# A change to a kernel

A Trainium2 kernel in Tile. Each change is traced through the code before it is run; then its result is given, and at the end why.

## The inputs

From the reference program:

~~~python
kernel_name = 'mk_gnn_ffn_d2_gnn_r8_2711c7'
~~~

The reference program's inputs, by name, type and shape:

~~~text
x: float32 [12500, 256]
src: int32 [212500]
dst: int32 [212500]
L0_gnn_W: float32 [256, 256]
L0_gnn_att_src: float32 [4, 64]
L0_gnn_att_dst: float32 [4, 64]
L0_gnn_bias: float32 [256]
L0_ffn_Wr: float32 [256, 8]
L0_ffn_br: float32 [8]
L0_ffn_W1: float32 [8, 256, 256]
L0_ffn_b1: float32 [8, 256]
L0_ffn_g1: float32 [8, 256]
L0_ffn_be1: float32 [8, 256]
L0_ffn_m1: float32 [8, 256]
L0_ffn_v1: float32 [8, 256]
L0_ffn_W2: float32 [8, 256, 256]
L0_ffn_b2: float32 [8, 256]
L0_ffn_g2: float32 [8, 256]
L0_ffn_be2: float32 [8, 256]
L0_ffn_m2: float32 [8, 256]
L0_ffn_v2: float32 [8, 256]
L0_ffn_Wo: float32 [8, 256, 256]
L0_ffn_bo: float32 [8, 256]
L1_gnn_W: float32 [256, 256]
L1_gnn_att_src: float32 [8, 32]
L1_gnn_att_dst: float32 [8, 32]
L1_gnn_bias: float32 [256]
L1_gnn_gamma: float32 [256]
L1_gnn_beta: float32 [256]
L1_ffn_W_gat: float32 [256, 16]
L1_ffn_att_src: float32 [4, 4]
L1_ffn_att_dst: float32 [4, 4]
L1_ffn_b_gat: float32 [16]
L1_ffn_ln_gamma: float32 [16]
L1_ffn_ln_beta: float32 [16]
L1_ffn_W1: float32 [4, 256, 512]
L1_ffn_b1: float32 [4, 512]
L1_ffn_W2: float32 [4, 512, 256]
L1_ffn_b2: float32 [4, 256]
L1_ffn_edge_index: int32 [2, 131072]
~~~

## The kernel

This version passes the check below. Parts that the changes do not touch are left out, as marked.

~~~python
from contextlib import ExitStack
import concourse.bass as bass
import concourse.tile as tile
from concourse import mybir
from concourse.bass import ds
F32 = mybir.dt.float32
F32R = mybir.dt.float32r
BF16 = mybir.dt.bfloat16
I32 = mybir.dt.int32
AF = mybir.ActivationFunctionType
ALU = mybir.AluOpType
AX = mybir.AxisListType
PSUM = bass.MemoryType.PSUM
DRAM = bass.MemoryType.DRAM
N = 12500
D = 256
P = 128
NT = 125
NTILE = N // NT
NPAIR = NTILE // 2
E0 = 212500
R0, C0 = 125, 1700
EG = 131072
RG, CG = 128, 1024
T0 = 18
TG = 17
NTG = 66
NTH = 104
FP = 64
BP = 2560
NEG = -1.0e30
PADV = 255.0
SB0, SBG = 100, 128
def window(ap, dims):
    return bass.AP(ap.tensor, ap.offset, dims, runtime_checks=ap.runtime_checks)
class Graph:
    def __init__(self, H, W, T, E, blk, nblk):
        self.H, self.W, self.T, self.E = H, W, T, E
        self.C = W // H
        self.ROW = W + 2 * H
        self.blk, self.nblk = blk, nblk
        self.eps_den = None
def build(tc, d, out, stop=None, force_slow=False):
    with ExitStack() as ctx:
        _build(ctx, tc, tc.nc, d, out, stop, force_slow)
def _build(ctx, tc, nc, d, out, stop, force_slow):
    v, s, pe, gp, sy = nc.vector, nc.scalar, nc.tensor, nc.gpsimd, nc.sync
    s.preload_act_table_set("natural_log_exp_and_others")
    cp = ctx.enter_context(tc.tile_pool(name="const", bufs=1))
    dr = ctx.enter_context(tc.tile_pool(name="dram", bufs=1, space=DRAM))
    g0 = Graph(4, D, T0, E0, SB0, E0 // SB0)
    g1 = Graph(8, D, T0, E0, SB0, E0 // SB0)
    g2 = Graph(4, 16, TG, EG, SBG, EG // SBG)
    g0.tab = dr.tile([N, g0.ROW], F32, name="tab0")
    g1.tab = dr.tile([N, g1.ROW], F32, name="tab1")
    g2.tab = dr.tile([N, g2.ROW], F32, name="tab2")
    g0.srcp = g1.srcp = dr.tile([E0 + BP], I32, name="srcp0")
    g0.dlp = g1.dlp = dr.tile([FP + E0 + BP], BF16, name="dlp0")
    g2.srcp = dr.tile([EG + BP], I32, name="srcp2")
    g2.dlp = dr.tile([FP + EG + BP], BF16, name="dlp2")
    dst2 = dr.tile([EG + P], I32, name="dst2")
    dst0p = dr.tile([E0 + P], I32, name="dst0p")
    g0.dsti = g1.dsti = dst0p
    g2.dsti = dst2
    x2d = dr.tile([N, D], F32, name="x2d")
    x3d = dr.tile([N, D], F32, name="x3d")
    xt3d = dr.tile([NPAIR + 1, P, 2 * 2 * NT], F32, name="xt3d")
    bmm = dr.tile([2, 4096], F32, name="bmm")
    scd = dr.tile([2, 2048], F32, name="scd")
    ident = cp.tile([P, P], F32, name="ident")
    anti = cp.tile([P, P], F32, name="anti")
    identb = cp.tile([P, P], BF16, name="identb")
    antib = cp.tile([P, P], BF16, name="antib")
    iorow_i = cp.tile([P, P], I32, name="iorow_i")
    iocol_i = cp.tile([P, 1], I32, name="iocol_i")
    gp.iota(iorow_i, pattern=[[1, P]], base=0, channel_multiplier=0)
    gp.iota(iocol_i, pattern=[[1, 1]], base=0, channel_multiplier=1)
    iorow = cp.tile([P, P], F32, name="iorow")
    iocol = cp.tile([P, 2], F32, name="iocol")
# ... lines 80 to 83 left out
    rcol = cp.tile([P, 1], F32, name="rcol")
# ... lines 85 to 88 left out
    ones = cp.tile([P, 1], F32, name="ones")
    v.memset(ones, 1.0)
    thr = cp.tile([P, 2], F32, name="thr")
    v.tensor_scalar(thr[:, 0:1], iocol[:, 0:1], float(NT), None, ALU.mult)
    v.tensor_scalar(thr[:, 1:2], iocol[:, 0:1], float(NT), float(NT), ALU.mult, ALU.add)
    zeros = cp.tile([P, T0], F32, name="zeros")
    v.memset(zeros, 0.0)
    flag0 = cp.tile([1, 1], I32, name="flag0")
    g0.rpi = g1.rpi = cp.tile([1, NTH], I32, name="rpi0")
    def bcast(pool, name, ap, n, rows=NT):
        t = pool.tile([rows, n], F32, name=name)
        sy.dma_start(t, ap.partition_broadcast(rows))
        return t
    def attw(pool, g, name, w, asrc, adst):
        H, W = g.H, g.W
        wc = pool.tile([P, 2, g.ROW], F32, name=f"wc{name}")
        sy.dma_start(wc[:, :, 0:W], w.rearrange("(k p) c -> p k c", p=P))
        with tc.tile_pool(name=f"attw{name}", bufs=1) as tp:
            ab = tp.tile([P, 2, W], F32, name="ab")
            sy.dma_start(ab[:, 0, :], asrc.rearrange("h c -> (h c)").partition_broadcast(P))
            sy.dma_start(ab[:, 1, :], adst.rearrange("h c -> (h c)").partition_broadcast(P))
            for k in range(2):
                for q in range(2):
                    pr = tp.tile([P, W], F32, name=f"pr{k}{q}")
# ... lines 113 to 117 left out
    def pads(g, pp):
        pi = pp.tile([P, BP // P], I32, name="pi")
        pb = pp.tile([P, FP], BF16, name="pb")
        v.memset(pi, 0)
        v.memset(pb, PADV)
        sy.dma_start(g.srcp[ds(g.E, BP)].rearrange("(p f) -> p f", p=P), pi)
        sy.dma_start(g.dlp[ds(FP + g.E, BP)].rearrange("(p f) -> p f", p=P), pb[:, : BP // P])
        sy.dma_start(g.dlp[0:FP].rearrange("(o f) -> o f", o=1), pb[0:1, :])
        return pi
    def local_numbers(g, pp, df, rows, cols):
        q = pp.tile([rows, cols], F32, name="q")
        big = 1.5 * 2.0**23
        v.tensor_scalar(q, df, 1.0 / (2 * NT), -0.498, ALU.mult, ALU.add)
        v.tensor_scalar(q, q, big, None, ALU.add)
        v.tensor_scalar(q, q, big, None, ALU.subtract)
        dl = pp.tile([rows, cols], BF16, name="dl")
        v.scalar_tensor_tensor(dl, q, -2.0 * NT, df, ALU.mult, ALU.add)
        sy.dma_start(g.dlp[ds(FP, g.E)].rearrange("(p f) -> p f", f=cols), dl)
    def row_starts(g, pp, pps, df, rows, cols, nt, name):
        cmp = pp.tile([rows, NTH], F32, name="cmp")
        thrr = pp.tile([P, NTH], F32, name="thrr")
        v.tensor_scalar(thrr, iorow[:, :NTH], float(NT), None, ALU.mult)
        v.tensor_scalar(cmp, thrr[:rows], df[:, cols - 1 : cols], None, ALU.is_gt)
        pr = pps.tile([P, 512], F32, name="mm")
        pe.matmul(pr[:NTH, 0:1], cmp, ones[:rows], start=True, stop=True)
        rf = pp.tile([NTH, 1], F32, name="rf")
        v.tensor_scalar(rf, pr[:NTH, 0:1], float(rows - 1), None, ALU.min)
        ri = pp.tile([NTH, 1], I32, name="ri")
        v.tensor_copy(ri, rf)
        rowi = pp.tile([NTH, cols], I32, name="rowi")
# ... lines 148 to 150 left out
        rowf = pp.tile([NTH, cols], F32, name="rowf")
        v.tensor_copy(rowf, rowi)
        cnt = pp.tile([NTH, 1], F32, name="cnt")
        v.tensor_scalar(rowf, rowf, thr[:NTH, 0:1], 0.0, ALU.is_lt, ALU.add, accum_out=cnt)
        rpc = pp.tile([NTH, 1], F32, name="rpc")
        v.scalar_tensor_tensor(rpc, rf, float(cols), cnt, ALU.mult, ALU.add)
        pr2 = pps.tile([P, 512], F32, name="mm")
        pe.matmul(pr2[0:1, :NTH], rpc, ident[:NTH, :NTH], start=True, stop=True)
        rpr = pp.tile([1, NTH], F32, name="rpr")
# ... lines 160 to 163 left out
        df1 = pp.tile([1, NTH], F32, name="df1")
        v.tensor_tensor(df1[:, :nt], rpr[:, 1 : nt + 1], rpr[:, 0:nt], ALU.subtract)
        ok = pp.tile([1, 4], F32, name="ok")
        mx = pp.tile([1, 2], F32, name="mx")
        v.tensor_reduce(mx[:, 0:1], df1[:, :nt], AX.X, ALU.max)
        v.tensor_scalar(ok[:, 0:1], mx[:, 0:1], win, None, ALU.is_le)
        df2 = pp.tile([1, NTH], F32, name="df2")
# ... lines 171 to 175 left out
    with tc.tile_pool(name="pre0", bufs=1) as pp, tc.tile_pool(name="pre0p", bufs=1, space=PSUM) as pps:
# ... lines 177 to 180 left out
        di = pp.tile([R0, C0], I32, name="di")
        sy.dma_start(di, d["dst"].rearrange("(p f) -> p f", f=C0))
        nx = pp.tile([R0, 1], I32, name="nx")
        v.memset(nx, N)
        sy.dma_start(nx[0 : R0 - 1], d["dst"].rearrange("(p f) -> p f", f=C0)[1:R0, 0:1])
        df = pp.tile([R0, C0 + 1], F32, name="df")
# ... lines 187 to 189 left out
        vio = pp.tile([R0, C0], F32, name="vio")
        viof = pp.tile([R0, 1], F32, name="viof")
        v.tensor_tensor(vio, df[:, 0:C0], df[:, 1 : C0 + 1], ALU.is_gt)
        v.tensor_reduce(viof, vio, AX.X, ALU.add)
        vps = pps.tile([1, 1], F32, name="vps")
# ... lines 195 to 197 left out
        okm = pp.tile([1, 1], F32, name="okm")
# ... lines 199 to 202 left out
    flag2 = cp.tile([1, 1], I32, name="flag2")
    g2.rpi = cp.tile([1, NTH], I32, name="rpi2")
    def sort_steps(pp, pps):
        ei = d["L1_ffn_edge_index"]
        esrc = pp.tile([P, CG], I32, name="esrc")
        edst = pp.tile([P, CG], I32, name="edst")
        sy.dma_start(esrc, ei[0].rearrange("(p f) -> p f", f=CG))
        sy.dma_start(edst, ei[1].rearrange("(p f) -> p f", f=CG))
        ka = pp.tile([P, CG], F32, name="ka")
        kb = pp.tile([P, CG], F32, name="kb")
# ... lines 213 to 215 left out
        sgn = pp.tile([P, 8], F32, name="sgn")
        bit = pp.tile([P, 1], I32, name="bit")
# ... lines 218 to 220 left out
        sgx = pp.tile([P, 8], F32, name="sgx")
        v.tensor_tensor(sgx[:, 0:6], sgn[:, 0:6], sgn[:, 1:7], ALU.mult)
        v.tensor_scalar(sgx[:, 7:8], sgn[:, 0:1], -1.0, None, ALU.mult)
        cur = [ka, kb]
        def negate(view, sc=-1.0):
            v.tensor_scalar(view, view, sc, None, ALU.mult)
        def stage(j):
            a, b = cur
            av = a.rearrange("p (n two w) -> p n two w", two=2, w=1 << j)
            bv = b.rearrange("p (n two w) -> p n two w", two=2, w=1 << j)
            v.tensor_tensor(bv[:, :, 0, :], av[:, :, 0, :], av[:, :, 1, :], ALU.min)
            v.tensor_tensor(bv[:, :, 1, :], av[:, :, 0, :], av[:, :, 1, :], ALU.max)
            cur.reverse()
        def turn():
            a, b = cur
            for hlf in range(2):
                pt = pps.tile([P, 512], F32, name="mm")
                for q in range(4):
                    c = (hlf * 4 + q) * P
                    pe.transpose(pt[:, q * P : (q + 1) * P], a[:, c : c + P], ident)
                s.copy(b[:, hlf * 512 : (hlf + 1) * 512], pt)
            cur.reverse()
# ... lines 243 to 274 left out
        df = pp.tile([RG, CG], F32, name="df")
# ... lines 276 to 281 left out
        okm = pp.tile([1, 1], F32, name="okm")
# ... lines 283 to 286 left out
    def rstd_of(sp, var, eps, name):
        sh = list(var.shape)
        vp = sp.tile(sh, F32, name=f"vp{name}")
        v.tensor_scalar(vp, var, eps, None, ALU.add)
        y = sp.tile(sh, F32, name=f"ry{name}")
        s.activation(y, vp, AF.Ln)
        s.activation(y, y, AF.Exp, scale=-0.5)
        t = sp.tile(sh, F32, name=f"rt{name}")
# ... lines 295 to 302 left out
    def layernorm(sp, xt, name):
        n = xt.shape[0]
        st = sp.tile([n, 6], F32, name=f"bst{name}")
        v.bn_stats(st, xt)
        mv = sp.tile([n, 2], F32, name=f"bmv{name}")
        v.bn_aggr(mv, st)
        y = rstd_of(sp, mv[:, 1:2], 1e-5, name)
        xn = sp.tile([n, D], F32, name=f"xn{name}")
        v.tensor_scalar(xn, xt, mv[:, 0:1], y, ALU.subtract, ALU.mult)
        return xn
    def turned(pm, xn):
        pt = pm.tile([P, 2, NT], F32, name="mm")
        for k in range(2):
            pe.transpose(pt[:, k, :], xn[:, k * P : (k + 1) * P], ident[:NT, :NT])
        return pt
    def table(sp, pm, g, wc, xT, i):
        pt = pm.tile([P, 512], F32, name="mm")
        for k in range(2):
            pe.matmul(pt[:NT, : g.ROW], xT[:, k, :], wc[:, k, :], start=(k == 0), stop=(k == 1))
        row = sp.tile([NT, g.ROW], F32, name="row", bufs=1)
        s.copy(row, pt[:NT, : g.ROW])
        sy.dma_start(g.tab[ds(i * NT, NT), :], row)
    def load_own(sp, g, i, bufs=None, name="own"):
        own = sp.tile([NT, g.ROW], F32, name=name, bufs=bufs)
        sy.dma_start(own, g.tab[ds(i * NT, NT), :])
        return own
    class Edges:
        def __init__(self, c, g, nt, ch, ring, wide, pu=2):
            self.g, self.nt, self.ch, self.wide = g, nt, ch, wide
            self.w = c.enter_context(tc.tile_pool(name="fw", bufs=2))
            self.r = c.enter_context(tc.tile_pool(name="fr", bufs=ring))
            self.po = c.enter_context(tc.tile_pool(name="fpo", bufs=1, space=PSUM))
            self.pc = c.enter_context(tc.tile_pool(name="fpc", bufs=1, space=PSUM))
            self.pu = c.enter_context(tc.tile_pool(name="fpu", bufs=pu, space=PSUM))
            self.ph = c.enter_context(tc.tile_pool(name="fph", bufs=1, space=PSUM))
            k = c.enter_context(tc.tile_pool(name="fk", bufs=1))
            H, T = g.H, g.T
            self.Q = [k.tile([P, 2, H, T], F32, name=f"Q{q}") for q in range(2)]
            self.z = [k.tile([P, 3 * H], F32, name=f"z{q}") for q in range(2)]
            self.fz = [k.tile([P, 3 * H], BF16, name=f"fz{q}") for q in range(2)]
            self.S = [k.tile([2 * H, P + 1], F32, name=f"S{q}") for q in range(2)]
            for q in range(2):
                v.memset(self.Q[q], NEG)
                v.memset(self.z[q], 0.0)
                v.memset(self.fz[q], 0.0)
                v.memset(self.S[q], NEG)
            self.cols = [(t, min(ch, T - t)) for t in range(0, T, ch)]
            self.chunks = [(i, q) for i in range(nt) for q in range(len(self.cols))]
            self.next = 0
            self.m = {}
            for _ in range(ring):
                self.gather()
        def gather(self):
            if self.next == len(self.chunks):
                return
            i, q = self.chunks[self.next]
            self.next += 1
            if q == 0:
                self.m[i] = self.pre(i)
            m, g = self.m[i], self.g
            H, T, W = g.H, g.T, g.W
            t0, n = self.cols[q]
            R = self.r.tile([P, self.ch, g.ROW], F32, name="R")
            for t in range(n):
                gp.indirect_dma_start(
                    out=R[:, t, :], out_offset=None, in_=g.tab[:, :],
                    in_offset=bass.IndirectOffsetOnAxis(ap=m["idx"][:, t0 + t : t0 + t + 1], axis=0))
            asc = m["asc"]
            s.copy(asc[:, 0, :, t0 : t0 + n], R[:, 0:n, W : W + H].rearrange("p t h -> p h t"))
            m["R"].append(R)
            if t0 + n == T:
                self.chain(m)
        def pre(self, i):
            g, w = self.g, self.w
            H, T, W, ROW = g.H, g.T, g.W, g.ROW
            par = i % 2
            m = dict(i=i, R=[])
            idx = w.tile([P, T + 1], I32, name="idx", bufs=3)
# ... lines 381 to 383 left out
            dlw = w.tile([P, T + 2], BF16, name="dlw")
            sy.dma_start(dlw, window(g.dlp[ds(st + (FP - 1), P * T + 2)], [[T, P], [1, T + 2]]))
            drow = w.tile([NT, P * T], BF16, name="drow")
# ... lines 387 to 389 left out
            prs = w.tile([NT, 3, 2 * H], BF16, name="prs")
            r1 = w.tile([NT, 2 * H], F32, name="r1")
# ... lines 392 to 397 left out
            aos = w.tile([P, 2, H, T], F32, name="aos")
            if self.wide:
                ao = self.po.tile([P, T, 3, 2 * H], F32, name="ao")
# ... lines 401 to 407 left out
            else:
                ao = self.po.tile([P, T, 2 * H], F32, name="ao")
# ... lines 410 to 413 left out
            nb = w.tile([P, T + 1], F32, name="nb")
            v.tensor_tensor(nb, dlw[:, 1 : T + 2], dlw[:, 0 : T + 1], ALU.not_equal)
            v.tensor_scalar(nb, nb, NEG, None, ALU.mult)
            nbm = w.tile([P, T], F32, name="nbm")
# ... lines 418 to 421 left out
            fm = w.tile([P, 2, T], F32, name="fm")
            v.tensor_tensor_scan(fm[:, 0, :], nb[:, 0:T], zeros[:, :T], 0.0, ALU.add, ALU.min)
            v.tensor_tensor_scan(fm[:, 1, :], nb[:, T:0:-1], zeros[:, :T], 0.0, ALU.add, ALU.min)
            ib = w.tile([P, 1], F32, name="ib")
# ... lines 426 to 430 left out
            pc = self.pc.tile([P, 2 * P + 2 * H], F32, name="pc")
            pe.matmul(pc[: 2 * H, 0:P], fz[:, 0 : 2 * H], identb, start=True, stop=False)
            pe.matmul(pc[: 2 * H, 0:P], fz[:, H : 3 * H], antib, start=False, stop=True)
            fs = w.tile([2 * H, P], BF16, name="fs")
            s.copy(fs, pc[: 2 * H, 0:P])
            es = w.tile([P, H, T], F32, name="es")
# ... lines 437 to 439 left out
            asc = w.tile([P, 2, H, T], F32, name="asc")
            m.update(idx=idx, own=own, oht=oht, aos=aos, fm=fm, fs=fs, pc=pc, es=es, asc=asc)
            return m
        def chain(self, m):
            g, w = self.g, self.w
            H, T, W, ROW = g.H, g.T, g.W, g.ROW
# ... lines 446 to 449 left out
            sc = w.tile([P, 2, H, T], F32, name="sc")
# ... lines 451 to 457 left out
            srv = w.tile([2 * H, P], F32, name="srv")
# ... lines 459 to 462 left out
            e2 = w.tile([P, 2, H, T], F32, name="e2")
# ... lines 464 to 467 left out
            seg = w.tile([P, H, T], F32, name="seg")
# ... lines 469 to 479 left out
        def sums(self, i):
            if i >= self.nt:
                return None, load_own(self.w, self.g, i, 2, "own_alone")
            g, w, m = self.g, self.w, self.m.pop(i)
            H, T, W, C = g.H, g.T, g.W, g.C
            ohs = []
            for t0, n in self.cols:
                po = self.ph.tile([P, 8, P], BF16, name="po")
                for t in range(n):
                    pe.transpose(po[:, t, :NT], m["oht"][:, :, t0 + t], identb[:NT, :NT])
                oh = w.tile([P, self.ch, NT], F32, name="oh", bufs=len(self.cols))
                s.copy(oh[:, 0:n, :], po[:, 0:n, :NT])
                ohs.append(oh)
            U = self.pu.tile([P, g.ROW], F32, name="U")
# ... lines 494 to 499 left out
            return U[:NT], m["own"]
    class SlowPools:
        def __init__(self, c):
            self.w = c.enter_context(tc.tile_pool(name="sw", bufs=1))
            self.p = c.enter_context(tc.tile_pool(name="sp", bufs=1, space=PSUM))
            k = c.enter_context(tc.tile_pool(name="sk", bufs=1))
            self.base = k.tile([P, 1], F32, name="base")
    def slow_ranges(g, c, name):
        k = c.enter_context(tc.tile_pool(name="srk", bufs=1))
        rng = k.tile([1, 2 * NTH], I32, name=f"rng{name}")
        nb, blk = g.nblk, g.blk
        rows = R0 if g is not g2 else RG
        per = nb // rows
        with tc.tile_pool(name="sr", bufs=1) as pp, tc.tile_pool(name="srp", bufs=1, space=PSUM) as pps:
            di = pp.tile([rows, per, blk], I32, name="di")
            sy.dma_start(di, g.dsti[0 : g.E].rearrange("(p a b) -> p a b", a=per, b=blk))
            df = pp.tile([rows, per, blk], F32, name="df")
            v.tensor_copy(df, di)
            for q, op in enumerate((ALU.max, ALU.min)):
                bm = pp.tile([rows, per], F32, name=f"bm{q}")
                v.tensor_reduce(bm, df, AX.X, op)
                sy.dma_start(bmm[q, 0:nb].rearrange("(p a) -> p a", a=per), bm)
            b1 = pp.tile([NTH, nb], F32, name="b1")
            b2 = pp.tile([NTH, nb], F32, name="b2")
            sy.dma_start(b1, bmm[0, 0:nb].partition_broadcast(NTH))
            sy.dma_start(b2, bmm[1, 0:nb].partition_broadcast(NTH))
            v.tensor_scalar(b1, b1, thr[:NTH, 0:1], None, ALU.is_ge)
            v.tensor_scalar(b2, b2, thr[:NTH, 1:2], None, ALU.is_lt)
            v.tensor_tensor(b1, b1, b2, ALU.mult)
            ii = pp.tile([NTH, nb], I32, name="ii")
            gp.iota(ii, pattern=[[1, nb]], base=0, channel_multiplier=0)
            io = pp.tile([NTH, nb], F32, name="io")
            v.tensor_copy(io, ii)
            lh = pp.tile([NTH, 2], F32, name="lh")
            v.scalar_tensor_tensor(b2, io, 1.0, b1, ALU.add, ALU.mult)
            v.tensor_reduce(lh[:, 1:2], b2, AX.X, ALU.max)
            v.tensor_scalar(io, io, -1.0, 8192.0, ALU.mult, ALU.add)
            v.tensor_tensor(b2, io, b1, ALU.mult)
            v.tensor_reduce(lh[:, 0:1], b2, AX.X, ALU.max)
            v.tensor_scalar(lh[:, 0:1], lh[:, 0:1], -1.0, 8192.0, ALU.mult, ALU.add)
            v.tensor_tensor(lh[:, 0:1], lh[:, 0:1], lh[:, 1:2], ALU.min)
            for q in range(2):
                pr = pps.tile([1, NTH], F32, name="pr")
                pe.matmul(pr, lh[:, q : q + 1], ident[:NTH, :NTH], start=True, stop=True)
                v.tensor_copy(rng[:, q * NTH : (q + 1) * NTH], pr)
        return rng
    def agg_slow(sl, g, i, rng, own):
        H, W, ROW, C, B = g.H, g.W, g.ROW, g.C, g.blk
        w = sl.w
        lo = nc.values_load(rng[0:1, ds(i, 1)], min_val=0, max_val=g.nblk - 1)
        hi = nc.values_load(rng[0:1, ds(i + NTH, 1)], min_val=0, max_val=g.nblk)
        nmx = w.tile([NT, H], F32, name="nmx")
        v.memset(nmx, NEG)
        acc = w.tile([NT, ROW], F32, name="acc")
        v.memset(acc, 0.0)
        def block(e):
            si = w.tile([B, 1], I32, name="si")
            sy.dma_start(si, g.srcp[ds(e * B, B)].rearrange("(p o) -> p o", o=1))
            di = w.tile([B, 1], I32, name="sdi")
            sy.dma_start(di, g.dsti[ds(e * B, B)].rearrange("(p o) -> p o", o=1))
            R = w.tile([B, ROW], F32, name="sR")
# ... lines 561 to 563 left out
            rel = w.tile([B, 1], F32, name="rel")
            v.tensor_copy(rel, di)
            v.tensor_tensor(rel, rel, sl.base[:B], ALU.subtract)
            oh = w.tile([B, NT], F32, name="soh")
            v.tensor_scalar(oh, iorow[:B, :NT], rel, None, ALU.is_equal)
            return R, oh
        with tc.For_i(lo, hi, 1) as e:
            R, oh = block(e)
            ohm = w.tile([B, NT], F32, name="ohm")
            v.tensor_scalar(ohm, oh, -NEG, NEG, ALU.mult, ALU.add)
            for h in range(H):
                X = w.tile([B, NT], F32, name="X")
                v.scalar_tensor_tensor(X, oh, R[:, W + h : W + h + 1], ohm, ALU.mult, ALU.add)
                px = sl.p.tile([NT, B], F32, name="px")
                pe.transpose(px, X, ident[:B, :B])
                mx = w.tile([NT, 1], F32, name="smx")
# ... lines 580 to 582 left out
        adm = w.tile([NT, 2 * H], F32, name="adm")
# ... lines 584 to 587 left out
        es = w.tile([NT, H], F32, name="es")
# ... lines 589 to 592 left out
        with tc.For_i(lo, hi, 1) as e:
            R, oh = block(e)
            pt = sl.p.tile([NT, B], F32, name="px")
            pe.transpose(pt, oh, ident[:B, :B])
            ohT = w.tile([NT, B], F32, name="ohT")
            v.tensor_copy(ohT, pt)
            pa = sl.p.tile([B, 2 * H], F32, name="pa")
            pe.matmul(pa, ohT, adm, start=True, stop=True)
            ee = w.tile([B, H], F32, name="ee")
# ... lines 602 to 608 left out
            pu = sl.p.tile([NT, W + H], F32, name="spu")
            pe.matmul(pu, oh, R[:, 0 : W + H], start=True, stop=True)
            v.tensor_tensor(acc[:, 0 : W + H], acc[:, 0 : W + H], pu, ALU.add)
        return acc
    def normalised(sp, g, U, own):
        H, W, ROW, C = g.H, g.W, g.ROW, g.C
        dw = sp.tile([NT, 2 * H], F32, name="dw")
        s.copy(dw, U[:, W:ROW])
        ws = sp.tile([NT, H], F32, name="ws")
        v.scalar_tensor_tensor(ws, dw[:, 0:H], 0.0, dw[:, H : 2 * H], ALU.is_equal, ALU.add)
        tot = sp.tile([NT, H], F32, name="tot")
        v.tensor_tensor(tot, dw[:, 0:H], ws, ALU.add)
        if g.eps_den:
            v.tensor_scalar(tot, tot, g.eps_den, None, ALU.add)
        v.reciprocal(tot, tot)
        y = sp.tile([NT, W], F32, name=f"y{W}", bufs=1)
        yv = y.rearrange("p (h c) -> p h c", h=H)
        v.tensor_tensor(yv, own[:, 0:W].rearrange("p (h c) -> p h c", h=H), ws.unsqueeze(2).to_broadcast([NT, H, C]), ALU.mult)
        v.tensor_tensor(y, y, U[:, 0:W], ALU.add)
        v.tensor_tensor(yv, yv, tot.unsqueeze(2).to_broadcast([NT, H, C]), ALU.mult)
        return y
    def split(eng, hi, lo, x):
        s.copy(hi, x)
        eng.tensor_tensor(lo, x, hi, ALU.subtract)
    def mm3(ps, wh, wl, xh, xl, first, last):
        pe.matmul(ps, wh, xh, start=first, stop=False)
        pe.matmul(ps, wh, xl, start=False, stop=False)
        pe.matmul(ps, wl, xh, start=False, stop=last)
    E8 = 8
    wA = ctx.enter_context(ExitStack())
    wp = wA.enter_context(tc.tile_pool(name="wp", bufs=1))
    WF = []
    for n in ("W1", "W2", "Wo"):
        WF.append((wp.tile([P, E8, 2, D], F32R, name=f"{n}h"), wp.tile([P, E8, 2, D], F32R, name=f"{n}l")))
    Wrh = wp.tile([P, 2, E8], F32R, name="Wrh")
    Wrl = wp.tile([P, 2, E8], F32R, name="Wrl")
    bo = wp.tile([E8, D], F32, name="bo")
# ... lines 646 to 650 left out
    with ExitStack() as c0:
        k0 = c0.enter_context(tc.tile_pool(name="k0", bufs=1))
        sp = c0.enter_context(tc.tile_pool(name="p0", bufs=2))
        pm = c0.enter_context(tc.tile_pool(name="p0p", bufs=2, space=PSUM))
        pw = c0.enter_context(tc.tile_pool(name="p0w", bufs=1, space=PSUM))
        wc0 = attw(k0, g0, "0", d["L0_gnn_W"], d["L0_gnn_att_src"], d["L0_gnn_att_dst"])
        def ffn0_weights():
            wr = k0.tile([P, 2, E8], F32, name="wr")
            sy.dma_start(wr, d["L0_ffn_Wr"].rearrange("(k p) e -> p k e", p=P))
            split(v, Wrh, Wrl, wr)
            for l in "12":
                ld = {}
                for q in ("b", "g", "be", "m", "v"):
                    t = k0.tile([16, P], F32, name=f"{q}{l}")
# ... lines 665 to 672 left out
                pt = pw.tile([P, 16], F32, name="ptw")
                pe.transpose(pt, ld["b"], ident[:16, :16])
                sb = wp.tile([P, 16], F32, name=f"shift{l}")
# ... lines 676 to 678 left out
            for l, n in enumerate(("W1", "W2", "Wo")):
                wf = k0.tile([P, E8, 2, D], F32, name="wf")
                sy.dma_start(wf, d[f"L0_ffn_{n}"].rearrange("e (k p) c -> p e k c", p=P))
                if l < 2:
                    sb = k0.tile([P, E8, D], F32, name="sbb")
# ... lines 684 to 690 left out
        GR = 4
        work = ffn0_weights()
        for q in range(NTILE // GR):
            x4 = sp.tile([NT, GR, D], F32, name="x4")
            sy.dma_start(x4, d["x"][ds(q * GR * NT, GR * NT), :].rearrange("(a p) c -> p a c", p=NT))
            st = sp.tile([NT, GR, 6], F32, name="st4")
            mv = sp.tile([NT, GR, 2], F32, name="mv4")
# ... lines 698 to 701 left out
            row = sp.tile([NT, GR, g0.ROW], F32, name="row4")
            for a in range(GR):
                v.tensor_scalar(x4[:, a], x4[:, a], mv[:, a, 0:1], r4[:, a : a + 1], ALU.subtract, ALU.mult)
            for b in range(0, GR, 2):
                pt = pm.tile([P, 2, 2, NT], F32, name="pt")
# ... lines 707 to 709 left out
                xT = sp.tile([P, 2, 2, NT], F32, name="xT")
                s.copy(xT, pt)
                for a in range(2):
                    pt = pm.tile([P, 512], F32, name="pr")
                    for k in range(2):
                        pe.matmul(pt[:NT, : g0.ROW], xT[:, a, k, :], wc0[:, k, :], start=(k == 0), stop=(k == 1))
                    if a == 0:
                        v.tensor_copy(row[:, b + a], pt[:NT, : g0.ROW])
                    else:
                        s.copy(row[:, b + a], pt[:NT, : g0.ROW])
            sy.dma_start(g0.tab[ds(q * GR * NT, GR * NT), :].rearrange("(a p) c -> p a c", p=NT), row)
            next(work, None)
        for _ in work:
            pass
    def softmax8(sp, lg):
        mx = sp.tile([NT, 1], F32, name="gmx")
        v.tensor_reduce(mx, lg, AX.X, ALU.max)
        v.tensor_scalar(mx, mx, -1.0, None, ALU.mult)
        ex = sp.tile([NT, E8], F32, name="gex")
        sm = sp.tile([NT, 1], F32, name="gsm")
        s.activation(ex, lg, AF.Exp, bias=mx, accum_out=sm)
        v.reciprocal(sm, sm)
        v.tensor_scalar(ex, ex, sm, None, ALU.mult)
        return ex
    def phase1_edges(sp, pm, pr, agg):
        xh = sp.tile([P, 2, 2 * NT], F32R, name="xh")
        xl = sp.tile([P, 2, 2 * NT], F32R, name="xl")
        x1 = []
        for k in range(2):
            i = pr * 2 + k
            xt = sp.tile([NT, D], F32, name="xt")
            sy.dma_start(xt, d["x"][ds(i * NT, NT), :])
            U, own = agg(i)
            y = normalised(sp, g0, U, own)
            v.tensor_tensor(xt, xt, bias0, ALU.add)
            xr = sp.tile([NT, D], F32, name="x1", bufs=4)
            v.tensor_tensor(xr, xt, y, ALU.add)
            xn = layernorm(sp, xr, "a")
            pt = turned(pm, xn)
            split(v, xh[:, :, k * NT : (k + 1) * NT], xl[:, :, k * NT : (k + 1) * NT], pt)
            x1.append(xr)
        return xh, xl, x1
    def phase1_nodes(sp, pm, pr, xh, xl, x1):
        gw = []
        for k in range(2):
            kk = slice(k * NT, (k + 1) * NT)
            pg = pm.tile([P, 512], F32, name="mm")
            for c in range(2):
                mm3(pg[:NT, :E8], xh[:, c, kk], xl[:, c, kk], Wrh[:, c, :], Wrl[:, c, :], c == 0, c == 1)
            lg = sp.tile([NT, E8], F32, name="lg")
            v.tensor_tensor(lg, pg[:NT, :E8], brb, ALU.add)
            w = softmax8(sp, lg)
            gw.append(w)
            pw = pm.tile([P, 512], F32, name="mm")
            pe.transpose(pw[:E8, :NT], w, ident[:NT, :NT])
            wT = sp.tile([E8, NT], F32, name="wT")
            s.copy(wT, pw[:E8, :NT])
            pb = pm.tile([P, 512], F32, name="mm")
            pe.matmul(pb[:NT, :D], wT, bo, start=True, stop=True)
            v.tensor_tensor(x1[k], x1[k], pb[:NT, :D], ALU.add)
        def hidden(e, l, hh, hl):
            wh, wl = WF[l]
            ps = pm.tile([P, 2, 2 * NT], F32, name="mm")
            hf = sp.tile([P, 2, 2 * NT], F32, name="hf")
            for j in range(2):
                jj = slice(j * P, (j + 1) * P)
                for c in range(2):
                    mm3(ps[:, j], wh[:, e, c, jj], wl[:, e, c, jj], hh[:, c, :], hl[:, c, :], c == 0, c == 1)
                s.activation(hf[:, j], ps[:, j], AF.Relu, bias=shifts[l][:, 2 * e + j : 2 * e + j + 1])
            nh = sp.tile([P, 2, 2 * NT], F32R, name="hh", bufs=4)
            nl = sp.tile([P, 2, 2 * NT], F32R, name="hl", bufs=4)
            split(v, nh, nl, hf)
            return nh, nl
        def outer(e, hh, hl):
            wh, wl = WF[2]
            for k in range(2):
                kk = slice(k * NT, (k + 1) * NT)
                po = pm.tile([P, 512], F32, name="mm")
                for c in range(2):
                    mm3(po[:NT, :D], hh[:, c, kk], hl[:, c, kk], wh[:, e, c, :], wl[:, e, c, :], c == 0, c == 1)
                v.scalar_tensor_tensor(x1[k], po[:NT, :D], gw[k][:, e : e + 1], x1[k], ALU.mult, ALU.add)
        h1, h2 = {}, {}
        for e in range(E8 + 2):
            if e < E8:
                h1[e] = hidden(e, 0, xh, xl)
            if 1 <= e <= E8:
                h2[e - 1] = hidden(e - 1, 1, *h1.pop(e - 1))
            if e >= 2:
                outer(e - 2, *h2.pop(e - 2))
        for k in range(2):
            i = pr * 2 + k
            sy.dma_start(x2d[ds(i * NT, NT), :], x1[k])
            xn = layernorm(sp, x1[k], "a")
            xTk = sp.tile([P, 2, NT], F32, name="xTk", bufs=1)
            s.copy(xTk, turned(pm, xn))
            table(sp, pm, g1, wc1, xTk, i)
    def stepped(sl, g, rng):
        def f(i):
            own = load_own(sl.w, g, i)
            u = agg_slow(sl, g, i, rng, own)
            v.tensor_scalar(sl.base, sl.base, float(NT), None, ALU.add)
            return u, own
        return f
    fl0 = nc.values_load(flag0[0:1, 0:1], min_val=0, max_val=1)
    with tc.If(fl0 > 0) as cmp:
        with ExitStack() as c:
            sp = c.enter_context(tc.tile_pool(name="s1", bufs=2))
            pm = c.enter_context(tc.tile_pool(name="pm1", bufs=4, space=PSUM))
            ed = Edges(c, g0, NTILE, 6, 5, True, 1)
            prev = None
            for pr in range(NPAIR + 1):
                cur = phase1_edges(sp, pm, pr, ed.sums) if pr < NPAIR else None
                if prev is not None:
                    phase1_nodes(sp, pm, pr - 1, *prev)
                prev = cur
    with cmp.Else():
        with ExitStack() as c:
            rng = slow_ranges(g0, c, "0")
            sl = SlowPools(c)
            sp = c.enter_context(tc.tile_pool(name="s1", bufs=2))
            pm = c.enter_context(tc.tile_pool(name="pm1", bufs=3, space=PSUM))
            v.memset(sl.base, 0.0)
            with tc.For_i(0, NPAIR, 1) as pr:
                phase1_nodes(sp, pm, pr, *phase1_edges(sp, pm, pr, stepped(sl, g0, rng)))
    wA.close()
    def dump(xd):
        with tc.tile_pool(name="dbg", bufs=2) as sp:
            for i in range(NTILE):
                t = sp.tile([NT, D], F32, name="t")
                sy.dma_start(t, xd[ds(i * NT, NT), :])
                sy.dma_start(out[ds(i * NT, NT), :], t)
    if stop == "p1":
        return dump(x2d)
    E4 = 4
    w1 = ctx.enter_context(tc.tile_pool(name="w1", bufs=1))
    V1 = [w1.tile([P, E4, 2, 512], F32R, name=f"V1{q}") for q in "hl"]
    V2 = [w1.tile([P, E4, 4, D], F32R, name=f"V2{q}") for q in "hl"]
    b2 = w1.tile([E4, D], F32, name="b2")
    b1 = w1.tile([P, 16], F32, name="b1")
    lt = w1.tile([NT, E4, E4], F32, name="lt")
# ... lines 850 to 852 left out
    def ffn1_weights(pp, pps):
        sy.dma_start(b2, d["L1_ffn_b2"])
        t = pp.tile([16, P], F32, name="b1t")
        sy.dma_start(t, d["L1_ffn_b1"].rearrange("e (j p) -> (e j) p", p=P))
        pt = pps.tile([P, 512], F32, name="mm")
# ... lines 858 to 863 left out
        for vt, n in ((V1, "L1_ffn_W1"), (V2, "L1_ffn_W2")):
            for e in range(E4):
                wf = pp.tile([P, 1024], F32, name="wf")
                src = d[n][e].rearrange("(k p) c -> p k c", p=P)
                sy.dma_start(wf.rearrange("p (k c) -> p k c", k=src.shape[1]), src)
                split(v, vt[0][:, e].rearrange("p k c -> p (k c)"), vt[1][:, e].rearrange("p k c -> p (k c)"), wf)
                yield
    def phase2_constants(pool):
        k = {}
        k["wc2"] = attw(pool, g2, "2", d["L1_ffn_W_gat"], d["L1_ffn_att_src"], d["L1_ffn_att_dst"])
        for q in ("bias", "gamma", "beta"):
            k[q] = bcast(pool, q, d[f"L1_gnn_{q}"], D)
        return k
    def phase2_tile(sp, pm, k, i, half, pair, agg):
        xt = sp.tile([NT, D], F32, name="xt")
        sy.dma_start(xt, x2d[ds(i * NT, NT), :])
        U, own = agg(i)
        y = normalised(sp, g1, U, own)
        v.tensor_tensor(y, y, k["bias"], ALU.add)
        yn = layernorm(sp, y, "a")
        v.tensor_tensor(yn, yn, k["gamma"], ALU.mult)
        v.tensor_tensor(xt, xt, k["beta"], ALU.add)
        x3 = sp.tile([NT, D], F32, name="x3")
        v.tensor_tensor(x3, xt, yn, ALU.add)
        sy.dma_start(x3d[ds(i * NT, NT), :], x3)
        xn = layernorm(sp, x3, "a")
        xTk = sp.tile([P, 2, NT], F32, name="xTk", bufs=1)
        s.copy(xTk, turned(pm, xn))
        sy.dma_start(
            xt3d[ds(pair, 1)].rearrange("o p (c a f) -> (o p) c a f", c=2, a=2)[:, :, half, :], xTk)
        table(sp, pm, g2, k["wc2"], xTk, i)
    fl0 = nc.values_load(flag0[0:1, 0:1], min_val=0, max_val=1)
    with tc.If(fl0 > 0) as cmp:
        with ExitStack() as c:
            kk = phase2_constants(c.enter_context(tc.tile_pool(name="k2", bufs=1)))
            sp = c.enter_context(tc.tile_pool(name="s2", bufs=2))
            pp = c.enter_context(tc.tile_pool(name="t2", bufs=1))
            pm = c.enter_context(tc.tile_pool(name="pm2", bufs=3, space=PSUM))
# ... lines 902 to 914 left out
    with cmp.Else():
        with ExitStack() as c:
            with tc.tile_pool(name="t2", bufs=1) as pp, tc.tile_pool(name="pm2", bufs=3, space=PSUM) as pm:
# ... lines 918 to 923 left out
            kk = phase2_constants(c.enter_context(tc.tile_pool(name="k2", bufs=1)))
            sp = c.enter_context(tc.tile_pool(name="s2", bufs=2))
            pm = c.enter_context(tc.tile_pool(name="pm2", bufs=3, space=PSUM))
# ... lines 927 to 933 left out
    def gates(sp, g, U, own):
        if U is None:
            y = sp.tile([NT, 16], F32, name="y16", bufs=1)
            v.tensor_scalar(y, own[:, 0:16], 1.0 / (1.0 + g.eps_den), None, ALU.mult)
        else:
            y = normalised(sp, g, U, own)
        v.tensor_tensor(y, y, bgat, ALU.add)
        st = sp.tile([NT, 6], F32, name="gst")
        v.bn_stats(st, y)
        mv = sp.tile([NT, 2], F32, name="gmv")
        v.bn_aggr(mv, st)
        r = rstd_of(sp, mv[:, 1:2], 1e-5, "g")
        v.tensor_scalar(y, y, mv[:, 0:1], r, ALU.subtract, ALU.mult)
        v.tensor_tensor(y, y, lng, ALU.mult)
        v.tensor_tensor(y, y, lnb, ALU.add)
        sco = sp.tile([NT, E4], F32, name="sco")
        v.tensor_reduce(sco, y.rearrange("p (h e) -> p e h", h=4), AX.X, ALU.add)
        v.tensor_scalar(sco, sco, 0.25, None, ALU.mult)
        sa = sco.unsqueeze(2).to_broadcast([NT, E4, E4])
        sb = sco.unsqueeze(1).to_broadcast([NT, E4, E4])
        gt = sp.tile([NT, E4, E4], F32, name="gt")
        eq = sp.tile([NT, E4, E4], F32, name="eq")
        v.tensor_tensor(gt, sb, sa, ALU.is_gt)
        v.tensor_tensor(eq, sb, sa, ALU.is_equal)
        v.tensor_tensor(eq, eq, lt, ALU.mult)
        v.tensor_tensor(gt, gt, eq, ALU.add)
        rk = sp.tile([NT, E4], F32, name="rk")
        v.tensor_reduce(rk, gt, AX.X, ALU.add)
        mx = sp.tile([NT, 1], F32, name="gmx")
        v.tensor_reduce(mx, sco, AX.X, ALU.max)
        v.tensor_scalar(mx, mx, -1.0, None, ALU.mult)
        ex = sp.tile([NT, E4], F32, name="gex4")
        s.activation(ex, sco, AF.Exp, bias=mx)
        v.scalar_tensor_tensor(ex, rk, 1.5, ex, ALU.is_lt, ALU.mult)
        sm = sp.tile([NT, 1], F32, name="gsm")
        v.tensor_reduce(sm, ex, AX.X, ALU.add)
        v.reciprocal(sm, sm)
        v.tensor_scalar(ex, ex, sm, None, ALU.mult)
        return ex
    def phase3_gates(sp, pm, pr, agg):
        acc, gw = [], []
        for k in range(2):
            i = pr * 2 + k
            xt = sp.tile([NT, D], F32, name="xt", bufs=6)
            sy.dma_start(xt, x3d[ds(i * NT, NT), :])
            U, own = agg(i)
            w = gates(sp, g2, U, own)
            wk = sp.tile([NT, E4], F32, name="wk", bufs=6)
            v.tensor_copy(wk, w)
            gw.append(wk)
            pw = pm.tile([P, 512], F32, name="mm")
            pe.transpose(pw[:E4, :NT], w, ident[:NT, :NT])
            wT = sp.tile([E4, NT], F32, name="wT")
            s.copy(wT, pw[:E4, :NT])
            pb = pm.tile([P, 512], F32, name="mm")
            pe.matmul(pb[:NT, :D], wT, b2, start=True, stop=True)
            v.tensor_tensor(xt, xt, pb[:NT, :D], ALU.add)
            acc.append(xt)
        return acc, gw
    def phase3_nodes(sp, pm, pr, acc, gw):
        xT = sp.tile([P, 2, 2 * NT], F32, name="xTp")
        sy.dma_start(xT, xt3d[ds(pr, 1)].rearrange("o p (c f) -> (o p) c f", c=2))
        xh = sp.tile([P, 2, 2 * NT], F32R, name="xh")
        xl = sp.tile([P, 2, 2 * NT], F32R, name="xl")
        split(v, xh, xl, xT)
        for e in range(E4):
            hf = sp.tile([P, 4, 2 * NT], F32, name="hf")
            hh = sp.tile([P, 4, 2 * NT], F32R, name="hh")
            hl = sp.tile([P, 4, 2 * NT], F32R, name="hl")
            for jp in range(2):
                ps = pm.tile([P, 2, 2 * NT], F32, name="mm")
# ... lines 1005 to 1012 left out
            for k in range(2):
                kk = slice(k * NT, (k + 1) * NT)
                po = pm.tile([P, 512], F32, name="mm")
# ... lines 1016 to 1020 left out
    flb = cp.tile([1, 1], I32, name="flagb")
    v.tensor_tensor(flb, flag0, flag2, ALU.mult)
    fl2 = nc.values_load(flb[0:1, 0:1], min_val=0, max_val=1)
    with tc.If(fl2 > 0) as cmp:
        with ExitStack() as c:
            sp = c.enter_context(tc.tile_pool(name="s3", bufs=2))
            pm = c.enter_context(tc.tile_pool(name="pm3", bufs=3, space=PSUM))
# ... lines 1028 to 1040 left out
    with cmp.Else():
        with ExitStack() as c:
            rng = slow_ranges(g2, c, "2")
            sl = SlowPools(c)
            sp = c.enter_context(tc.tile_pool(name="s3", bufs=2))
            pm = c.enter_context(tc.tile_pool(name="pm3", bufs=3, space=PSUM))
# ... lines 1047 to 1049 left out
_INS = [
# ... lines 1051 to 1057 left out
def kernel(**inputs):
# ... lines 1059 to 1063 left out
    for name in _INS:
        a = np.ascontiguousarray(inputs[name])
        arrays[f"in_{name}"] = a
        d[name] = nc.dram_tensor(f"in_{name}", a.shape, mybir.dt.from_np(a.dtype), kind="ExternalInput").ap()
    out = nc.dram_tensor("out", (N, D), F32, kind="ExternalOutput").ap()
# ... lines 1069 to 1073 left out
~~~

## The check

Each version is built for the chip and then run in the instruction-level simulator with its race detector on. The run must end, and the outputs must be finite and agree with the reference within bounds. A version can fail by a data race, a semaphore race, a deadlock, NaN or inf, wrong values, a read of memory that it has not written, or a refusal by the build. The simulator fills memory that was never written with NaN and refuses most reads of bytes that still belong to an earlier tile. Tile gives a tile its slot at its first write; tiles of one tag take their slots in the order in which the code first writes them, while other ready work may be reordered; a deadlock over slots is found when the kernel is built.

## Change 1, to the kernel above

~~~diff
--- before.py
+++ after.py
@@ -490,6 +490,7 @@
                 oh = w.tile([P, self.ch, NT], F32, name="oh", bufs=len(self.cols))
                 s.copy(oh[:, 0:n, :], po[:, 0:n, :NT])
                 ohs.append(oh)
+            yield
             U = self.pu.tile([P, g.ROW], F32, name="U")
             for (t0, n), R, oh in zip(self.cols, m["R"], ohs):
                 Rh = R[:, 0:n, 0:W].rearrange("p t (h c) -> p t h c", h=H)
@@ -497,6 +498,7 @@
                 for t in range(n):
                     pe.matmul(U[:NT], oh[:, t, :], R[:, t, :], start=(t0 + t == 0), stop=(t0 + t == T - 1))
                 self.gather()
+                yield
             return U[:NT], m["own"]
     class SlowPools:
         def __init__(self, c):
@@ -610,7 +612,7 @@
             pe.matmul(pu, oh, R[:, 0 : W + H], start=True, stop=True)
             v.tensor_tensor(acc[:, 0 : W + H], acc[:, 0 : W + H], pu, ALU.add)
         return acc
-    def normalised(sp, g, U, own):
+    def normalised(sp, g, U, own, y=None):
         H, W, ROW, C = g.H, g.W, g.ROW, g.C
         dw = sp.tile([NT, 2 * H], F32, name="dw")
         s.copy(dw, U[:, W:ROW])
@@ -621,7 +623,8 @@
         if g.eps_den:
             v.tensor_scalar(tot, tot, g.eps_den, None, ALU.add)
         v.reciprocal(tot, tot)
-        y = sp.tile([NT, W], F32, name=f"y{W}", bufs=1)
+        if y is None:
+            y = sp.tile([NT, W], F32, name=f"y{W}", bufs=1)
         yv = y.rearrange("p (h c) -> p h c", h=H)
         v.tensor_tensor(yv, own[:, 0:W].rearrange("p (h c) -> p h c", h=H), ws.unsqueeze(2).to_broadcast([NT, H, C]), ALU.mult)
         v.tensor_tensor(y, y, U[:, 0:W], ALU.add)
@@ -725,7 +728,7 @@
         mx = sp.tile([NT, 1], F32, name="gmx")
         v.tensor_reduce(mx, lg, AX.X, ALU.max)
         v.tensor_scalar(mx, mx, -1.0, None, ALU.mult)
-        ex = sp.tile([NT, E8], F32, name="gex")
+        ex = sp.tile([NT, E8], F32, name="gex", bufs=4)
         sm = sp.tile([NT, 1], F32, name="gsm")
         s.activation(ex, lg, AF.Exp, bias=mx, accum_out=sm)
         v.reciprocal(sm, sm)
@@ -734,25 +737,21 @@
     def phase1_edges(sp, pm, pr, agg):
         xh = sp.tile([P, 2, 2 * NT], F32R, name="xh")
         xl = sp.tile([P, 2, 2 * NT], F32R, name="xl")
-        x1 = []
+        x1, gw = [], []
         for k in range(2):
             i = pr * 2 + k
+            kk = slice(k * NT, (k + 1) * NT)
             xt = sp.tile([NT, D], F32, name="xt")
             sy.dma_start(xt, d["x"][ds(i * NT, NT), :])
-            U, own = agg(i)
-            y = normalised(sp, g0, U, own)
+            U, own = yield from agg(i)
+            xr = sp.tile([NT, D], F32, name="x1", bufs=5)
+            normalised(sp, g0, U, own, xr)
             v.tensor_tensor(xt, xt, bias0, ALU.add)
-            xr = sp.tile([NT, D], F32, name="x1", bufs=4)
-            v.tensor_tensor(xr, xt, y, ALU.add)
+            v.tensor_tensor(xr, xr, xt, ALU.add)
             xn = layernorm(sp, xr, "a")
-            pt = turned(pm, xn)
-            split(v, xh[:, :, k * NT : (k + 1) * NT], xl[:, :, k * NT : (k + 1) * NT], pt)
+            split(v, xh[:, :, kk], xl[:, :, kk], turned(pm, xn))
             x1.append(xr)
-        return xh, xl, x1
-    def phase1_nodes(sp, pm, pr, xh, xl, x1):
-        gw = []
-        for k in range(2):
-            kk = slice(k * NT, (k + 1) * NT)
+            yield
             pg = pm.tile([P, 512], F32, name="mm")
             for c in range(2):
                 mm3(pg[:NT, :E8], xh[:, c, kk], xl[:, c, kk], Wrh[:, c, :], Wrl[:, c, :], c == 0, c == 1)
@@ -766,7 +765,10 @@
             s.copy(wT, pw[:E8, :NT])
             pb = pm.tile([P, 512], F32, name="mm")
             pe.matmul(pb[:NT, :D], wT, bo, start=True, stop=True)
-            v.tensor_tensor(x1[k], x1[k], pb[:NT, :D], ALU.add)
+            v.tensor_tensor(xr, xr, pb[:NT, :D], ALU.add)
+            yield
+        return xh, xl, x1, gw
+    def phase1_experts(sp, pm, xh, xl, x1, gw):
         def hidden(e, l, hh, hl):
             wh, wl = WF[l]
             ps = pm.tile([P, 2, 2 * NT], F32, name="mm")
@@ -796,19 +798,35 @@
                 h2[e - 1] = hidden(e - 1, 1, *h1.pop(e - 1))
             if e >= 2:
                 outer(e - 2, *h2.pop(e - 2))
+            yield
+    def phase1_rows(sp, pm, pr, x1):
         for k in range(2):
             i = pr * 2 + k
             sy.dma_start(x2d[ds(i * NT, NT), :], x1[k])
             xn = layernorm(sp, x1[k], "a")
             xTk = sp.tile([P, 2, NT], F32, name="xTk", bufs=1)
             s.copy(xTk, turned(pm, xn))
+            yield
             table(sp, pm, g1, wc1, xTk, i)
+            yield
+    def done(gen):
+        while True:
+            try:
+                next(gen)
+            except StopIteration as e:
+                return e.value
+    def woven(*gens):
+        todo = sorted((lo + (hi - lo) * (q + 1) / n, j) for j, (g, n, lo, hi) in enumerate(gens) for q in range(n))
+        for _, j in todo:
+            next(gens[j][0], None)
+        return [done(g[0]) for g in gens]
     def stepped(sl, g, rng):
         def f(i):
             own = load_own(sl.w, g, i)
             u = agg_slow(sl, g, i, rng, own)
             v.tensor_scalar(sl.base, sl.base, float(NT), None, ALU.add)
             return u, own
+            yield
         return f
     fl0 = nc.values_load(flag0[0:1, 0:1], min_val=0, max_val=1)
     with tc.If(fl0 > 0) as cmp:
@@ -816,12 +834,13 @@
             sp = c.enter_context(tc.tile_pool(name="s1", bufs=2))
             pm = c.enter_context(tc.tile_pool(name="pm1", bufs=4, space=PSUM))
             ed = Edges(c, g0, NTILE, 6, 5, True, 1)
-            prev = None
-            for pr in range(NPAIR + 1):
-                cur = phase1_edges(sp, pm, pr, ed.sums) if pr < NPAIR else None
-                if prev is not None:
-                    phase1_nodes(sp, pm, pr - 1, *prev)
-                prev = cur
+            state = {}
+            none = iter(())
+            for pr in range(NPAIR + 2):
+                ed_ = phase1_edges(sp, pm, pr, ed.sums) if pr < NPAIR else none
+                ex = phase1_experts(sp, pm, *state[pr - 1]) if 1 <= pr <= NPAIR else none
+                ro = phase1_rows(sp, pm, pr - 2, state.pop(pr - 2)[2]) if pr >= 2 else none
+                state[pr] = woven((ed_, 12, 0.0, 0.9), (ex, 10, 0.0, 1.0), (ro, 4, 0.0, 0.4))[0]
     with cmp.Else():
         with ExitStack() as c:
             rng = slow_ranges(g0, c, "0")
@@ -830,7 +849,9 @@
             pm = c.enter_context(tc.tile_pool(name="pm1", bufs=3, space=PSUM))
             v.memset(sl.base, 0.0)
             with tc.For_i(0, NPAIR, 1) as pr:
-                phase1_nodes(sp, pm, pr, *phase1_edges(sp, pm, pr, stepped(sl, g0, rng)))
+                st = done(phase1_edges(sp, pm, pr, stepped(sl, g0, rng)))
+                done(phase1_experts(sp, pm, *st))
+                done(phase1_rows(sp, pm, pr, st[2]))
     wA.close()
     def dump(xd):
         with tc.tile_pool(name="dbg", bufs=2) as sp:
@@ -877,7 +898,7 @@
     def phase2_tile(sp, pm, k, i, half, pair, agg):
         xt = sp.tile([NT, D], F32, name="xt")
         sy.dma_start(xt, x2d[ds(i * NT, NT), :])
-        U, own = agg(i)
+        U, own = done(agg(i))
         y = normalised(sp, g1, U, own)
         v.tensor_tensor(y, y, k["bias"], ALU.add)
         yn = layernorm(sp, y, "a")
@@ -976,7 +997,7 @@
             i = pr * 2 + k
             xt = sp.tile([NT, D], F32, name="xt", bufs=6)
             sy.dma_start(xt, x3d[ds(i * NT, NT), :])
-            U, own = agg(i)
+            U, own = done(agg(i))
             w = gates(sp, g2, U, own)
             wk = sp.tile([NT, E4], F32, name="wk", bufs=6)
             v.tensor_copy(wk, w)
~~~

### Trace

1. Hunks in order.
   - `sums`: a `yield` before `U`, and one after each `self.gather()`.
   - `normalised`: optional destination `y`.
   - `softmax8`: tag `gex` gets `bufs=4`.
   - `phase1_edges`: now a generator; tag `x1` goes from 4 to 5 buffers, the result is built in `xr`, and the gate code (`pg`, `lg`, `wT`, `pb`) moves in.
   - `phase1_experts`: the expert loop, one yield per trip.
   - `phase1_rows`: the x2d store, layernorm and `table`, two yields per tile.
   - `done`, `woven`: Python drivers. `stepped`: `f` becomes a generator.
   - Fast loop: `NPAIR + 2` trips, three stages. Slow loop: the stages in turn.
   - `phase2_tile`, `phase3_gates`: `done(agg(i))`.

2. Can `woven` swallow a return value? `next(gens[j][0], None)` would lose it if the generator ended there, and `done` would then return None. The edges generator gets 12 calls. Its yields per tile are one before `U`, one per entry of `self.cols`, one after `split` and one after the `pb` add. `Edges(c, g0, NTILE, 6, 5, True, 1)` with T = 18 gives starts 0, 6, 12, so 1 + 3 + 2 = 6 per tile and 12 per pair. Call 12 stops on the last yield, and `done` resumes it to `return xh, xl, x1, gw`. For g0 the early return at `i >= self.nt` is never taken, since i reaches at most 99 and nt is 100. The value survives.

3. Are the other counts right? Experts: `range(E8 + 2)` gives 10 yields for 10 calls. Rows: 4 yields for 4 calls. After each last yield only a return remains, so the final `done` sweep emits no late instructions.

4. State indices.
   - pr = 0: only edges; `state[0]` is a four-tuple, matching the four parameters after `pm` in `phase1_experts`.
   - pr = 1: experts of 0.
   - pr = 2: experts of 1, and rows of 0 with `state.pop(0)[2]`, which is x1.
   - pr = 50: edges is `none`, experts of 49, rows of 48; `state[50]` is None.
   - pr = 51: rows of 49, nothing else; `state[50]` is never unpacked.

   Exhausted `none` yields None from `next(..., None)` and from `done`. All 100 tiles of x2d and tab1 are written.

5. Suspicion: three pairs hold x1 tiles at once, which makes six for five slots. Edges call n sits at 0.9·n/12. Call 5 (0.375) first writes `xr` for k = 0 through `normalised`, and call 11 (0.825) for k = 1. Rows calls sit at 0.1, 0.2, 0.3 and 0.4. Call 1 holds the last reads of x1[0] (store and layernorm), call 3 those of x1[1]. At 0.375 both tiles of pr−2 already have their last readers in the code, so the live set is two from pr−1 plus the new one, then four at 0.825. Five slots hold them, and any slot waited for is freed by earlier code. No cycle.

6. Does `gex` survive until the experts read it? `gw.append(w)` stores the softmax tile itself, and `outer` reads `gw[k][:, e : e + 1]` one trip later. At pr, calls 6 and 12 write two new tiles while two of pr−1 are still read up to 1.0: four live, four slots. The two of pr−2 had their last reads in the previous weave. `bufs=2` would have failed here; the changed argument closes it.

7. `xh` and `xl` have two slots. Edges first writes them at call 5 of pr. Pair pr−1 is being read by `hidden(e, 0, xh, xl)` and pair pr−2 was last read by its experts in weave pr−1. Two live. The gate matmuls read only `kk`, which `split` has just written, and the experts start after both halves exist.

8. Expert temporaries: at trip e, h1[e−1], h1[e], h2[e−2] and h2[e−1] need four `hh` and four `hl`; `bufs=4` provides that, and no other stage uses those tags in pool s1.

9. Could a tile of a shared tag stay open across a yield and starve another stage? `mm` has four slots: `turned` is consumed by `split` or `s.copy` before the yield, `pg`, `pw` and `pb` are drained inside call 6 or 12, `ps` and `po` inside one expert trip, `pt` of `table` inside one call. The layernorm tags of name "a" are likewise consumed before the next yield by edges and rows alike. `xTk` has one slot and is held over one yield, but the only other user in the same weave is the next k of the same generator, after `table` has read it. `xt` with two slots is used by edges alone in this scope. Nothing is held across stages.

10. Does interleaving break the accumulation into `U`? The three chunks now have other matmuls between them. The Trainium skill's PSUM page says a first matmul clears bits over its own 2 KiB bank only. `U` is 264 × 4 = 1056 bytes in its own pool tile, padded to one bank, so the others touch different banks. The start flag is set only at `t0 + t == 0`. Banks: fpo, fpc, fpu and fph one each, pm four; eight in all, unchanged. `U` is read in call 5, and the next `U` is first written in call 8, so its single slot is free in code order.

11. Do `oh` and the ring change order? `oh` has `bufs=len(self.cols)`, three tiles read before the next `sums` starts. Gathers keep the sequence they had among themselves, and `own` is still read by `normalised` after the third gather. Parts of `pre`, `chain` and `sums` are left out; their mutual order is the same sequence of calls.

12. In-place result: `xr` is [125, 256], as `y` was. The first instruction writes all of it from `own` and `ws`; then `y + U`, with one PSUM input, which the Trainium skill allows on VectorE; then the scale by `tot`, then `xr + xt` after `bias0` was added to `xt`. The sum is the same. The ln input, gate and `pb` add follow in the old order, and the experts add to x1 before rows reads it.

13. Space in s1: `x1` adds 1024 bytes per partition, the dropped `y256` (one buffer) returns 1024, `gex` adds 2 × 32 = 64. Growth is tiny; the total cannot be formed from the printed lines.

14. Generator callers: `f` in `stepped` has a `yield` after `return`, so it is a generator, and `yield from` or `done` receives `(u, own)`. Phase 3 with `U is None` still gets the tuple through `StopIteration.value`. The slow loop finishes edges, experts and rows inside each `For_i` trip, with four x1 and two gex live at most. `done` is defined before phase 2 uses it.

15. Weighing: no fault found. The riskiest new access is the delayed read of `gw[k]` a whole trip after it was written, closed by `name="gex", bufs=4`; next is the reuse of x1, closed by rows ending at 0.4 ahead of the sixth tile at 0.825. What remains is unseen lines and 64 bytes of space. The forecast is that the version passes.

Verdict before the run: it passes the check (chance of passing: 91 in 100).

### Result

The version passed the check.

## Why change 1 passed

A near version deadlocked:

~~~text
DeadlockException: Deadlock detected!
Tile gex_3140 (needed by I-3142, InstActivation from kernel.py::733) is waiting for a slot of tag 'gex' (without tag= or offset=, a tile's tag is its name) of pool 's1' (bufs=2); all of that tag's slots are held by gex_2432, gex_2699.
Tile own_4928 (needed by I-4929, InstDMACopy from kernel.py::327) is waiting for a slot of tag 'own' (without tag= or offset=, a tile's tag is its name) of pool 'fw' (bufs=3); all of that tag's slots are held by own_3370, own_3890, own_4408.
[cut]
~~~

From that version to this one:

~~~diff
--- before.py
+++ after.py
@@ -729,5 +729,5 @@
         v.tensor_reduce(mx, lg, AX.X, ALU.max)
         v.tensor_scalar(mx, mx, -1.0, None, ALU.mult)
-        ex = sp.tile([NT, E8], F32, name="gex")
+        ex = sp.tile([NT, E8], F32, name="gex", bufs=4)
         sm = sp.tile([NT, 1], F32, name="gsm")
         s.activation(ex, lg, AF.Exp, bias=mx, accum_out=sm)
~~~

The most fragile place is the `gex` tag. `gw.append(w)` keeps the softmax tile itself, and `outer` reads `gw[k][:, e : e + 1]` one trip of the `pr` loop later, in `phase1_experts`. Meanwhile `phase1_edges` of the next pair writes two more `gex` tiles, at its calls 6 and 12 (0.45 and 0.9). So four are live, and `bufs=4` gives four slots.

Without that argument the tag has the pool's two. The near version's message fits the third tile: `gex_3140` waits while `gex_2432` and `gex_2699` hold both slots. The holders are likely pair 0's two softmax tiles.

The printed code shows a likely way for the wait to close. `pw` in tag `mm` is transposed from that third tile and comes in code before the remaining `po` tiles of `outer`. Tiles of one tag are first written in code order, so the readers that would free the old `gex` tiles stand behind it. The `own_4928` wait is likely a consequence; the rest of the message is cut.

The deciding rule is slot count against tiles still to be read, from the code and the message. The original kernel lived on two: `phase1_nodes` made and read both `gex` tiles before the next pair's.

On a chip. No chip run of this version is shown, and a pass in the simulator leaves that open.

The trace in hindsight. The forecast was right. Step 6 decided it: four live `gex` tiles, four slots, and "`bufs=2` would have failed here", which the near run bears out. One false detail: step 14 says "four x1 and two gex live at most" in the slow loop; each trip makes only two `x1` tiles, one per `k`, and finishes with them. The counts of 12, 10 and 4 calls, the `x1` live set of four, and eight PSUM banks recount correctly. Step 9 did not follow the `mm` order through `pw`, the likely link that turns a short `gex` into a cycle. Step 13 could form no space total, and step 11 rested on left-out parts of `pre`, `chain` and `sums`; the pass settles both for the build and simulator.

To carry over. When a stage is split so that a tile is read one loop trip later, count that tag's tiles still awaiting a read when the next trip writes new ones, and compare with its `bufs`. Here the gate weights needed four where the unsplit stage needed two.
